# A change to a kernel

A Trainium2 kernel in raw Bass. Each change is traced through the code before it is run; then its result is given, and at the end why.

## The inputs

The reference program's inputs, by name, type and shape:

~~~text
x: float32 [6250, 256]
src: int32 [106250]
dst: int32 [106250]
edge_attr_256: float32 [106250, 256]
L0_gnn_W1: float32 [256, 256]
L0_gnn_b1: float32 [256]
L0_gnn_W2: float32 [256, 256]
L0_gnn_b2: float32 [256]
L0_mix_wq: float32 [256, 256]
L0_mix_bq: float32 [256]
L0_mix_wk: float32 [256, 256]
L0_mix_bk: float32 [256]
L0_mix_wv: float32 [256, 256]
L0_mix_bv: float32 [256]
L0_mix_wo: float32 [256, 256]
L0_mix_bo: float32 [256]
L0_ffn_Wr: float32 [256, 8]
L0_ffn_br: float32 [8]
L0_ffn_W1: float32 [8, 256, 512]
L0_ffn_b1: float32 [8, 512]
L0_ffn_W2: float32 [8, 512, 256]
L0_ffn_b2: float32 [8, 256]
L0_ffn_gamma: float32 [256]
L0_ffn_beta: float32 [256]
~~~

## The kernel

This version passes the check below. Parts that the changes do not touch are left out, as marked.

~~~python
import numpy as np
import concourse.bass as bass
from concourse import mybir
from contextlib import ExitStack
F32 = mybir.dt.float32
F32R = mybir.dt.float32r
I32 = mybir.dt.int32
U32 = mybir.dt.uint32
ALU = mybir.AluOpType
ACT = mybir.ActivationFunctionType
AX = mybir.AxisListType
N = 6250
D = 256
KC = D // 128
NE = 106250
TOK = 125
NT = N // TOK
BLK = 2 * TOK
NB = N // BLK
# ... lines 20 to 23 left out
EPS = 1e-5
SLOPE = 0.015
GRP, NG = 256, 4
SUP = GRP * NG
NSUP = -(-NE // SUP)
# ... lines 29 to 31 left out
GWIN = 32
SHIFT = 60
WIN = 160
PAD = 38
AGW = SHIFT * (NSUP - 1) + WIN
PW = SHIFT + WIN
assert NSUP % 2 == 0 and AGW >= PAD + N and N % BLK == 0
# ... lines 39 to 44 stand in the diff
    return not isinstance(b, int) or 0 <= b < n
def run_steps(eng, step, first, low, doubles, end):
    for k in range(first, low):
        step(k, k % 2)
    with eng.Fori(0, doubles) as i:
        for p in range(2):
            step(2 * i + (low + p), (low + p) % 2)
    for k in range(low + 2 * doubles, end):
        step(k, k % 2)
def three_products(pe, out, a, b, first, last):
    (ah, al), (bh, bl) = a, b
    pe.matmul(out, ah, bh, start=first, stop=False)
    pe.matmul(out, ah, bl, start=False, stop=False)
    return pe.matmul(out, al, bh, start=False, stop=last)
# ... lines 59 to 61 left out
def _build(nc, a, out, ctx):
    def sb(name, shape, dt=F32, stack=None):
        return (stack or ctx).enter_context(nc.sbuf_tensor(name, shape, dt))
    def sem(name, stack=None):
        return ctx.enter_context(nc.semaphore(name))
    ps = ctx.enter_context(nc.psum_tensor("ps", [128, 8, 512], F32))
    def bank(i, n=1):
        return ps[:, i:i + n, :].rearrange("p b n -> p (b n)")
    x = sb("x", [TOK, NT, D])
    mv = sb("mv", [TOK, NT, 2])
    rstd = sb("rstd", [TOK, NT, 1])
    half3 = sb("half3", [TOK, 1])
    nv, nh, ny, nw = (sb(n, [TOK, 2, 2, 1]) for n in ("nv", "nh", "ny", "nw"))
    ni = sb("ni", [TOK, 2, 2, 1], I32)
    mvs = sb("mvs", [TOK, 2, 2, 2])
    ident = sb("ident", [128, 128])
    ones = sb("ones", [128, 128])
    flag = sb("flag", [1, 1], I32)
    mean_t = sb("mean_t", [128, KC])
    agg_stack = ctx.enter_context(ExitStack())
    aggT = sb("aggT", [128, KC, AGW], F32, agg_stack)
    dstf = sb("dstf", [128, NSUP, 8], F32, agg_stack)
    edge_stack = ExitStack()
    ring = sb("ring", [128, 4, NG, 2 * D], F32, edge_stack)
# ... lines 86 to 90 left out
    rows = sb("rows", [128, 2, 2, D], F32, edge_stack)
    first_x = [sem(f"first_x{c}") for c in range(4)]
    x_in = [sem(f"x_in{c}") for c in range(2)]
    edges_in = [sem(f"edges_in{c}") for c in range(4)]
    edges_used = sem("edges_used")
    oh1_ready, oh2_ready = sem("oh1_ready"), sem("oh2_ready")
    rows_ps, rows_ready = sem("rows_ps"), sem("rows_ready")
    win_ps, agg_added = sem("win_ps"), sem("agg_added")
    consts = sem("consts")
    zeroed = sem("zeroed")
    EARLY = 5
    dst_in = sem("dst_in")
    dst_ready = sem("dst_ready")
# ... lines 104 to 119 left out
    def onehot1(dve, u, par):
        if due(2 * u - 2):
            dve.wait_ge(edges_used, 2 * u - 2)
        dve.tensor_tensor(
            oh1[:, par],
            rel[:, bass.ds(2 * u, 2), :].rearrange("p s c -> p (s c)").unsqueeze(2).to_broadcast([128, 16, GWIN]),
            iota[:, 0:GWIN].unsqueeze(1).to_broadcast([128, 16, GWIN]), ALU.is_equal).then_inc(oh1_ready, 1)
    def onehot2(dve, u, par):
        if due(u - 1):
            dve.wait_ge(win_ps, u - 1)
        dve.tensor_tensor(
            oh2[:, par],
            rowrel[:, bass.ds(2 * u, 2)].unsqueeze(2).to_broadcast([128, 2, WIN]),
            iota[:, 0:WIN].unsqueeze(1).to_broadcast([128, 2, WIN]), ALU.is_equal).then_inc(oh2_ready, 1)
# ... lines 134 to 145 left out
    def rows_out(act, u, par):
# ... lines 147 to 149 left out
        act.activation(rows[:, par], psR[:, :, :], ACT.Copy).then_inc(rows_ready, 1)
    def sum_windows(pe, u, par, follows):
# ... lines 152 to 156 left out
        for h in range(2):
            for f in range(KC):
                last = pe.matmul(psW[:, f, SHIFT * h:SHIFT * h + WIN], rows[:, par, h, 128 * f:128 * f + 128],
                                 oh2[:, par, h, :], start=(h == 0 and f == 0), stop=(h == 1 and f == 1),
                                 skip_group_check=True)
        last.then_inc(win_ps, 1)
    def add_window(dve, u, par):
# ... lines 164 to 166 left out
        if isinstance(u, int) and u in (0, EARLY):
            dve.wait_ge(zeroed, 1 if u == 0 else 2)
        w = aggT[:, :, bass.ds(2 * SHIFT * u, PW)]
        dve.tensor_tensor(w, w, psW[:, :, 0:PW], ALU.add).then_inc(agg_added, 1)
    root_seed, root_step = sem("root_seed"), sem("root_step")
    def root_of(par):
        return nv[:, par], nh[:, par], ni[:, par], ny[:, par], nw[:, par]
    def seed_root(dve, var, tiles_of, done):
        v, h, i, y, _ = tiles_of
        dve.tensor_scalar(v, var, EPS, None, ALU.add).then_inc(root_seed, 1)
        dve.tensor_scalar(h, var, EPS, -0.5, ALU.add, ALU.mult).then_inc(root_seed, 1)
        dve.wait_ge(root_seed, 4 * done + 1)
        dve.tensor_scalar(i, v.bitcast(I32), 1, None, ALU.logical_shift_right).then_inc(root_seed, 1)
        dve.wait_ge(root_seed, 4 * done + 3)
        dve.tensor_scalar(y.bitcast(I32), i, -1.0, MAGIC, ALU.mult, ALU.add).then_inc(root_seed, 1)
    def newton_root(pool, tiles_of, done):
        _, h, _, y, w = tiles_of
        pool.wait_ge(root_seed, 4 * done + 4)
        c = ROOT_OPS * done
        for it in range(ROOT_STEPS):
            if it:
                pool.wait_ge(root_step, c)
            pool.tensor_tensor(w, y, y, ALU.mult).then_inc(root_step, 1)
            pool.wait_ge(root_step, c + 1)
            pool.tensor_tensor(w, w, h, ALU.mult).then_inc(root_step, 1)
            pool.wait_ge(root_step, c + 2)
            pool.tensor_tensor(w, w, half3[:].unsqueeze(1).to_broadcast(w.shape), ALU.add).then_inc(root_step, 1)
            pool.wait_ge(root_step, c + 3)
            pool.tensor_tensor(y, y, w, ALU.mult).then_inc(root_step, 1)
            c = c + 4
# ... lines 197 to 216 left out
    def scratch(t, dims, shape, dt):
        flat = t[:].rearrange(dims).bitcast(dt)[:, 0:NSUP * shape]
# ... lines 219 to 230 left out
    w_in = [sem("w_in_kv"), sem("w_in_qo"), sem("b_in")]
    w_split, w_rest = sem("w_split"), sem("w_rest")
    stats, dchk = sem("stats"), sem("dchk")
    mask_ready = sem("mask_ready")
    bn1_ready, mv1_ready = sem("bn1_ready"), sem("mv1_ready")
    flag_ps, flag_set = sem("flag_ps"), sem("flag_set")
    xn_ready, xt_ps, xh_ready, xl_ready = sem("xn_ready"), sem("xt_ps"), sem("xh_ready"), sem("xl_ready")
    kv_ps, kvt_ready, ek_ready, kf_ready = (sem(n) for n in ("kv_ps", "kvt_ready", "ek_ready", "kf_ready"))
    kv_summed, kvm_f, kvm_h, kvm_l = sem("kv_summed"), sem("kvm_f"), sem("kvm_h"), sem("kvm_l")
# ... lines 240 to 244 left out
    with nc.Block() as block:
        @block.sync
        def _(sp):
            def load_x(b, par):
                if due(b - 5):
                    sp.wait_ge(bn1_ready, b - 1)
                sp.dma_start(x[:, bass.ds(2 * b, 2), :], xv[:, bass.ds(2 * b, 2), :]).then_inc(
# ... lines 252 to 268 left out
        def _(act):
# ... lines 270 to 275 left out
            act.activation(wkv[0][:], wraw[:].rearrange("p c a n -> p c (a n)"), ACT.Copy).then_inc(w_split, 1)
            def step(k, kp):
                if live(k + 1):
# ... lines 279 to 281 left out
                    act.activation(xt[0][:, 1 - kp], psT[:, :, :], ACT.Copy).then_inc(xh_ready, 1)
# ... lines 283 to 295 left out
                if isinstance(k, int) and k == 23:
                    act.wait_ge(w_in[1], 32)
                    act.activation(wq[0][:], wraw[:, :, 0, :], ACT.Copy).then_inc(w_split, 1)
                    act.activation(wo[0][:], wraw[:, :, 1, :], ACT.Copy).then_inc(w_split, 1)
# ... lines 300 to 303 left out
            act.activation(kvm[0][:], kvf, ACT.Copy).then_inc(kvm_h, 1)
        @block.gpsimd
        def _(pool):
# ... lines 307 to 321 left out
            pool.memset(aggT[:, :, 0:early], 0.0).then_inc(zeroed, 1)
# ... lines 323 to 325 left out
            def step(k, kp):
                newton_root(pool, root_of(kp), k + 4)
                if isinstance(k, int) and k == -3:
                    pool.memset(aggT[:, :, early:], 0.0).then_inc(zeroed, 1)
# ... lines 330 to 336 left out
            pool.wait_ge(kf_ready, NT)
# ... lines 338 to 342 left out
        def _(dve):
            def normalize(b, par):
                dve.wait_ge(root_step, ROOT_OPS * (b + 1))
# ... lines 346 to 353 left out
            def step(k, kp):
# ... lines 355 to 371 left out
                if live(k + 1):
                    dve.wait_ge(xh_ready, k + 2)
                    dve.tensor_tensor(xt[1][:, 1 - kp], psT[:, :, :], xt[0][:, 1 - kp].bitcast(F32),
                                      ALU.subtract).then_inc(xl_ready, 1)
# ... lines 376 to 381 left out
                if isinstance(k, int) and k == -2:
                    dve.wait_ge(w_split, 1)
                    dve.tensor_tensor(wkv[1][:], wraw[:].rearrange("p c a n -> p c (a n)"), wkv[0][:].bitcast(F32),
                                      ALU.subtract).then_inc(w_rest, 1)
                    dve.wait_ge(w_in[2], 48)
                    dve.wait_ge(consts, 5)
                if live(k - 1):
                    for t in range(2):
# ... lines 390 to 393 left out
                        dve.scalar_tensor_tensor(kf[:, 1 - kp, t, :], ek[:, t, :], 1.0, rk[:, t, :],
                                                 ALU.min, ALU.add).then_inc(kf_ready, 1)
                if live(k):
                    for t in range(2):
# ... lines 398 to 400 left out
                        dve.tensor_tensor(kvt[:, kp, t, :, 0:128], psKV[t][0:TOK, :].rearrange("p (a n) -> p a n", a=4),
                                          bkv[:], ALU.add).then_inc(kvt_ready, 1)
                if isinstance(k, int) and k == 1:
                    dve.wait_ge(flag_ps, 1)
                    dve.tensor_copy(flag[:], bank(7)[0:1, 0:1]).then_inc(flag_set, 1)
                    dve.wait_ge(dst_ready, 7)
                if isinstance(k, int) and k == 24:
                    dve.wait_ge(w_split, 3)
                    dve.tensor_tensor(wq[1][:], wraw[:, :, 0, :], wq[0][:].bitcast(F32), ALU.subtract).then_inc(w_rest, 1)
                    dve.tensor_tensor(wo[1][:], wraw[:, :, 1, :], wo[0][:].bitcast(F32), ALU.subtract).then_inc(w_rest, 1)
# ... lines 411 to 422 left out
            dve.tensor_tensor(rel[:].rearrange("p s (g j) -> p (s g) j", j=2), d4,
                              basef[:].rearrange("p s g -> p (s g)").unsqueeze(2).to_broadcast([128, NSUP * NG, 2]),
                              ALU.subtract).then_inc(dchk, 1)
            dve.tensor_tensor(rowrel[:], rowrel[:], rowoff[:], ALU.add).then_inc(dchk, 1)
# ... lines 427 to 441 left out
            dve.tensor_reduce(badsum[:], bad[:], AX.X, ALU.add).then_inc(dchk, 1)
            run_steps(dve, step, -2, 3, 9, 26)
            dve.wait_ge(kv_summed, NB)
# ... lines 445 to 452 left out
            dve.tensor_tensor(kvm[1][:], kvf, kvm[0][:].bitcast(F32), ALU.subtract).then_inc(kvm_l, 1)
        @block.tensor
        def _(pe):
            pe.wait_ge(consts, 4)
            def step(k, kp):
# ... lines 458 to 466 left out
                if isinstance(k, int) and k == 0:
                    pe.wait_ge(dchk, 9)
                    pe.matmul(bank(7)[0:1, 0:1], badsum[:], ones[:, 0:1], start=True, stop=True).then_inc(flag_ps, 1)
# ... lines 470 to 473 left out
                if live(k):
# ... lines 475 to 478 left out
                    for t in range(2):
# ... lines 480 to 483 left out
                        for c in range(KC):
                            last = three_products(pe, psKV[t][0:TOK, :],
# ... lines 486 to 490 left out
                if live(k - 1):
                    pe.wait_ge(kf_ready, 2 * k)
                    for t in range(2):
                        for c in range(KC):
                            first = isinstance(k, int) and k == 1 and t == 0 and c == 0
                            end = isinstance(k, int) and k == NB and t == 1
                            last = pe.matmul(psA[:, c, :], kf[:, 1 - kp, t, 128 * c:128 * c + 128],
                                             kvt[:, 1 - kp, t, 2 + c, :], start=first, stop=end, skip_group_check=True)
                    last.then_inc(kv_summed, 1)
            run_steps(pe, step, -4, 3, 9, 26)
    s1.close()
    s2 = ExitStack()
    eq = sb("eq", [128, KC, BLK], F32, s2)
    rq = sb("rq", [128, KC, BLK], F32, s2)
    qf = sb("qf", [128, KC, BLK], F32, s2)
    qs = [sb(f"qs{i}", [128, 2, KC, BLK], F32R, s2) for i in range(2)]
    den = sb("den", [TOK, 2, KC, 4], F32, s2)
    rden = sb("rden", [TOK, 2, KC, 4], F32, s2)
    at = sb("at", [TOK, 2, 2, D], F32, s2)
    ats = [sb(f"ats{i}", [128, 2, KC, BLK], F32R, s2) for i in range(2)]
    b_out = sb("b_out", [TOK, D], F32, s2)
    b_out2 = sb("b_out2", [TOK, D], F32, s2)
    xnb = sb("xnb", [TOK, 2, D], F32, s2)
    b2_in, b2_sum = sem("b2_in"), sem("b2_sum")
    xn2_ready, xt2_ps, xh2_ready, xl2_ready = (sem(n) for n in ("xn2_ready", "xt2_ps", "xh2_ready", "xl2_ready"))
    q_ps, eq_ready, rq_ready, q_ready, qh_ready, ql_ready = (
        sem(n) for n in ("q_ps", "eq_ready", "rq_ready", "q_ready", "qh_ready", "ql_ready"))
    att_ps, den_ready, rden_ready, at_ready, at_t, ah_ready, al_ready = (
        sem(n) for n in ("att_ps", "den_ready", "rden_ready", "at_ready", "at_t", "ah_ready", "al_ready"))
    mix_ps, xnb_ready, x_xn, x_mixed = sem("mix_ps"), sem("xnb_ready"), sem("x_xn"), sem("x_mixed")
    def halves(i):
        return bank(i)[:, 0:KC * BLK].rearrange("p (c n) -> p c n", c=KC)
    def tiles(i):
        return bank(i)[0:TOK, :].rearrange("p (t n) -> p t n", t=2)
# ... lines 525 to 527 left out
    flat = ring[:].rearrange("p s g n -> p s (g n)")
    raw3 = flat[:, 0, 0:2 * KC * D].rearrange("p (w c n) -> p w c n", w=2, c=KC)
    w1 = wq
    w2 = [t[:].rearrange("p b c n -> p (b c n)")[:, 0:KC * D].rearrange("p (c n) -> p c n", c=KC) for t in xt]
    w3_in, w3_h, w3_l = sem("w3_in"), sem("w3_h"), sem("w3_l")
    g_edges = ring[:, 1]
    g_oh = flat[:, 2, 0:8 * BLK].rearrange("p (c n) -> p c n", c=8)
    g_node = flat[:, 3, 0:BLK]
    g_in, g_ready, g_ps, g_added, g_nodes, g_zero, agg_final = (
        sem(n) for n in ("g_in", "g_ready", "g_ps", "g_added", "g_nodes", "g_zero", "agg_final"))
# ... lines 538 to 550 stand in the diff
        def _(sp):
            def step(k, kp):
                load_pair(sp, k + (2 + U0), kp)
            run_steps(sp, step, 0, 2, 9, 22)
            sp.dma_start(b1[:], a["gnn_b1"]).then_inc(b1_in, 16)
            def load(n, src):
                sp.wait_ge(g_added, n + 1)
                sp.dma_start(g_edges, src).then_inc(g_in, 16)
            general = sp.value_load(flag[0:1, 0:1], min_val=0, max_val=512)
            with sp.If(general != 0):
                with sp.Fori(0, NB) as nb:
                    with sp.Fori(0, NSUP - 1) as s:
                        load(nb * NSUP + s, e_sup[bass.ds(s, 1)].rearrange("o p g n -> (o p) g n"))
# ... lines 564 to 566 left out
        def _(act):
            act.dma_start(b_out[:], bcast(a["bo"])).then_inc(b2_in, 16)
            act.dma_start(b_out2[:], bcast(a["gnn_b2"])).then_inc(b2_in, 16)
            def step(k, kp):
                if live(k + 1):
# ... lines 572 to 574 left out
                    act.activation(xt[0][:, 1 - kp], psT, ACT.Copy).then_inc(xh2_ready, 1)
                if live(k):
# ... lines 577 to 579 left out
                    for c in range(KC):
                        act.activation(eq[:, c, :], psQ[:, c, :], ACT.Exp, bias=bq[:, c:c + 1])
                        last = act.activation(rq[:, c, :], psQ[:, c, :], ACT.Relu, bias=bq[:, c:c + 1])
                    last.then_inc(eq_ready, 1)
                if live(k - 2):
                    act.wait_ge(at_t, k - 1)
                    if due(k - 3):
                        act.wait_ge(mix_ps, k - 3)
                    act.activation(ats[0][:, kp], psO, ACT.Copy).then_inc(ah_ready, 1)
                if live(k):
                    act.wait_ge(q_ready, k + 1)
                    if due(k - 1):
                        act.wait_ge(att_ps, k - 1)
                    act.activation(qs[0][:, kp], qf[:], ACT.Copy).then_inc(qh_ready, 1)
                if live(k + 2, NPAIR - U0):
                    rows_out(act, k + (2 + U0), kp)
                if isinstance(k, int) and k == 22:
                    act.wait_ge(edges_used, 2 * NPAIR - 2)
                    act.dma_start(raw3[:, 0], a["gnn_w1t"].rearrange("(c p) n -> p c n", p=128)).then_inc(w3_in, 16)
                    act.dma_start(raw3[:, 1], a["gnn_w2t"].rearrange("(c p) n -> p c n", p=128)).then_inc(w3_in, 16)
                if isinstance(k, int) and k == 24:
                    act.wait_ge(w3_in, 32)
                    act.wait_ge(q_ps, NB)
                    act.activation(w1[0][:], raw3[:, 0], ACT.Copy).then_inc(w3_h, 1)
                    act.activation(w2[0], raw3[:, 1], ACT.Copy).then_inc(w3_h, 1)
            def step3(k, kp):
# ... lines 606 to 622 stand in the diff
                        act.wait_ge(hf_ready, k - 1)
                    for c in range(KC):
                        last = act.activation(z[kp][:, c, :], psH[kp][:, c, :], ACT.Identity, bias=b1[:, c:c + 1])
                    last.then_inc(z_ready, 1)
            run_steps(act, step, -2, 4, 7, 26)
            act.wait_ge(b1_in, 16)
            act.wait_ge(agg_final, 1)
            step3(-1, 1)
            step(26, 0)
            run_steps(act, step3, 0, 3, 10, 26)
        @block.gpsimd
        def _(pool):
            pool.wait_ge(b2_in, 32)
            pool.tensor_tensor(b_out[:], b_out[:], b_out2[:], ALU.add).then_inc(b2_sum, 1)
            pool.wait_ge(b2_sum, 1)
            def step(k, kp):
                if live(k):
# ... lines 640 to 642 left out
                    pool.tensor_tensor(xnb[:], xn[:, kp], b_out[:].unsqueeze(1).to_broadcast([TOK, 2, D]), ALU.add)\
                        .then_inc(xnb_ready, 1)
                    pool.wait_ge(xnb_ready, k + 1)
                    xb = x[:, bass.ds(2 * k, 2), :]
                    pool.tensor_tensor(xb, xb, xnb[:], ALU.add).then_inc(x_xn, 1)
                    pool.wait_ge(qh_ready, k + 1)
                    pool.tensor_tensor(qs[1][:, kp], qf[:], qs[0][:, kp].bitcast(F32), ALU.subtract)\
                        .then_inc(ql_ready, 1)
# ... lines 651 to 665 stand in the diff
                if due(b - 1):
                    dve.wait_ge(xt2_ps, b - 1)
                    dve.wait_ge(x_xn, b - 1)
                for t in range(2):
                    last = dve.tensor_scalar(xn[:, par, t, :], x[:, bass.ds(2 * b + t, 1), :].rearrange("p o d -> p (o d)"),
                                             mv[:, bass.ds(2 * b + t, 1), 0:1].rearrange("p o d -> p (o d)"),
                                             rstd[:, bass.ds(2 * b + t, 1), :].rearrange("p o d -> p (o d)"),
                                             ALU.subtract, ALU.mult)
                last.then_inc(xn2_ready, 1)
            def step(k, kp):
                if live(k + 2, NPAIR - U0):
                    onehot2(dve, k + (2 + U0), kp)
                if live(k - 2):
                    dve.wait_ge(att_ps, k - 1)
                    dve.tensor_scalar(den[:], psN[:, :, :, 128:132], 1e-6, None, ALU.add).then_inc(den_ready, 1)
# ... lines 681 to 685 left out
                    for t in range(2):
                        last = dve.tensor_tensor(
                            at[:, kp, t, :].rearrange("p (c h n) -> p c h n", c=KC, h=4),
                            psN[:, t, :, 0:128].rearrange("p c (h n) -> p c h n", h=4),
                            rden[:, t].unsqueeze(3).to_broadcast([TOK, KC, 4, HD]), ALU.mult)
# ... lines 691 to 693 left out
                if live(k + 1):
                    dve.wait_ge(xh2_ready, k + 2)
                    dve.tensor_tensor(xt[1][:, 1 - kp], psT, xt[0][:, 1 - kp].bitcast(F32),
                                      ALU.subtract).then_inc(xl2_ready, 1)
                if live(k):
# ... lines 699 to 701 left out
                    dve.scalar_tensor_tensor(qf[:], eq[:], 1.0, rq[:], ALU.min, ALU.add).then_inc(q_ready, 1)
                if live(k - 2):
                    dve.wait_ge(ah_ready, k - 1)
                    dve.tensor_tensor(ats[1][:, kp], psO, ats[0][:, kp].bitcast(F32), ALU.subtract).then_inc(al_ready, 1)
# ... lines 706 to 709 left out
                if live(k - 3):
                    dve.wait_ge(mix_ps, k - 2)
                    dve.wait_ge(x_xn, k - 2)
                    xb = x[:, bass.ds(2 * (k - 3), 2), :]
                    dve.tensor_tensor(xb, xb, psM, ALU.add).then_inc(x_mixed, 1)
                if isinstance(k, int) and k == 25:
                    for i, w in enumerate((w1, w2)):
# ... lines 717 to 738 stand in the diff
                    for t in range(2):
# ... lines 740 to 753 stand in the diff
                dve.tensor_tensor(g_oh, dstf[:, bass.ds(s, 1), :].rearrange("p s c -> p (s c)").unsqueeze(2).to_broadcast([128, 8, BLK]),
                                  g_node.unsqueeze(1).to_broadcast([128, 8, BLK]), ALU.is_equal).then_inc(g_ready, 1)
                dve.wait_ge(g_ps, n + 1)
                w = aggT[:, :, bass.ds(BLK * nb + PAD, BLK)]
                dve.tensor_tensor(w, w, psG, ALU.add).then_inc(g_added, 1)
                dve.wait_ge(g_added, n + 2)
            dve.wait_ge(g_zero, 1)
            dve.wait_ge(agg_added, NPAIR)
            general = dve.value_load(flag[0:1, 0:1], min_val=0, max_val=512)
            with dve.If(general != 0):
                dve.memset(aggT[:], 0.0).then_inc(g_added, 1)
                dve.wait_ge(g_added, 1)
                with dve.Fori(0, NB) as nb:
                    dve.tensor_scalar(g_node, g_node, float(BLK), None, ALU.add).then_inc(g_nodes, 1)
# ... lines 768 to 774 left out
            step3(1, 1)
            step(27, 1)
            run_steps(dve, step3, 2, 6, 9, 30)
        @block.tensor
        def _(pe):
            def step(k, kp):
# ... lines 781 to 789 left out
                if live(k):
# ... lines 791 to 794 left out
                    for o in range(KC):
                        for c in range(KC):
                            last = three_products(pe, psQ[:, o, :], [w[:, c, 128 * o:128 * o + 128] for w in wq],
# ... lines 798 to 814 left out
                if live(k - 3):
# ... lines 816 to 819 left out
                    for t in range(2):
                        for c in range(KC):
                            last = three_products(pe, psM[:, t, :], [w[:, 1 - kp, c, TOK * t:TOK * t + TOK] for w in ats],
                                                  [w[:, c, :] for w in wo], c == 0, c == KC - 1)
                    last.then_inc(mix_ps, 1)
                if live(k - 1):
                    pe.wait_ge(ql_ready, k)
                    if isinstance(k, int) and k == 1:
                        pe.wait_ge(kvm_l, 1)
                    for t in range(2):
                        for c in range(KC):
                            last = three_products(pe, psN[:, t, c, :],
                                                  [w[:, 1 - kp, c, TOK * t:TOK * t + TOK] for w in qs],
                                                  [w[:, c, :] for w in kvm], True, True)
                    last.then_inc(att_ps, 1)
            def step3(k, kp):
                if live(k):
                    pe.wait_ge(gl_ready, k + 1)
                    if due(k - 1):
                        pe.wait_ge(z_ready, k - 1)
# ... lines 840 to 846 stand in the diff
                    if due(k - 3):
# ... lines 848 to 854 stand in the diff
            def sums(n):
                pe.wait_ge(g_in, 16 * n + 16)
                pe.wait_ge(g_ready, n + 1)
                for f in range(KC):
                    for c in range(8):
                        o = (c % 2) * D + 128 * f
                        last = pe.matmul(psG[:, f, :], g_edges[:, c // 2, o:o + 128], g_oh[:, c, :],
# ... lines 862 to 864 left out
            with pe.If(general != 0):
                with pe.Fori(0, NB * NSUP) as n:
                    sums(n)
            pe.end_ifs()
            for k in range(END2, 28):
                step(k, k % 2)
                if k == 25:
                    pe.wait_ge(w3_l, 2)
                if k in (25, 26):
                    step3(k - 25, (k - 25) % 2)
            run_steps(pe, step3, 2, 5, 10, 27)
    s2.close()
# ... lines 877 to 884 stand in the diff
    raw1 = sb("raw1", [128, TOPK, KC, FF])
    raw2 = sb("raw2", [128, TOPK, FC, D])
    ws2 = sb("ws2", [128, TOPK, FC, D])
    e1 = [sb(f"e1{i}", [128, TOPK, KC, FF], F32R) for i in range(2)]
    e2 = [sb(f"e2{i}", [128, TOPK, FC, D], F32R) for i in range(2)]
    eb1 = sb("eb1", [128, TOPK, FC])
    eb2 = sb("eb2", [TOK, TOPK, D])
    b2w = sb("b2w", [TOK, D])
    gamma, beta = sb("gamma", [TOK, D]), sb("beta", [TOK, D])
    wr = sb("wr", [128, KC, EXP])
    br = sb("br", [1, EXP])
    r = sb("r", [1, 12, EXP])
    idx = sb("idx", [1, EXP], U32)
    wb = sb("wb", [128, TOPK])
    r_in, r_dve, r_act, r_ps = sem("r_in"), sem("r_dve"), sem("r_act"), sem("r_ps")
    idx_ready = sem("idx_ready")
# ... lines 901 to 908 stand in the diff
    g = sb("g", [128, 4, 2, BLK])
    gs = [sb(f"gs{i}", [128, 2, 8, BLK], F32R) for i in range(2)]
    z5 = sb("z5", [TOK, 2, 2, D])
    bn5 = sb("bn5", [TOK, 2, 6])
    zn = sb("zn", [TOK, 2, D])
    zg = sb("zg", [TOK, 2, D])
    o5 = sb("o5", [TOK, 2, 2, D])
    names = ("xn5_ready", "u5_ready", "xt5_ps", "xh5_ready", "xl5_ready", "f_ps", "g_act", "gh_done", "gl_done",
             "e_ps", "z5_ready", "bn5_ready", "mv5_ready", "zn_ready", "zg_ready", "x1b_ready", "o5_ready")
    (xn5_ready, u5_ready, xt5_ps, xh5_ready, xl5_ready, f_ps, g_act, gh_done, gl_done,
     e_ps, z5_ready, bn5_ready, mv5_ready, zn_ready, zg_ready, x1b_ready, o5_ready) = (sem(n) for n in names)
# ... lines 920 to 928 stand in the diff
    with nc.Block() as block:
        @block.sync
        def _(sp):
            sp.dma_start(wr[:], a["wr"].rearrange("(c p) n -> p c n", p=128)).then_inc(r_in, 16)
            sp.dma_start(br[:], a["br"]).then_inc(r_in, 16)
            sp.dma_start(gamma[:], bcast(a["gamma"])).then_inc(r_in, 16)
# ... lines 935 to 937 left out
            for i, e in enumerate(es):
                sp.dma_start(raw1[:, i], a["w1"].rearrange("e (c p) n -> e p c n", p=128)[bass.ds(e, 1)]
                             .rearrange("o p c n -> (o p) c n")).then_inc(e1_in[i], 16)
                sp.dma_start(eb1[:, i], a["b1"][bass.ds(e, 1)].rearrange("o p c -> (o p) c")).then_inc(e1_in[i], 16)
            for i, e in enumerate(es):
                sp.dma_start(raw2[:, i], a["w2"].rearrange("e (c p) n -> e p c n", p=128)[bass.ds(e, 1)]
                             .rearrange("o p c n -> (o p) c n")).then_inc(e2_in, 16)
                sp.dma_start(eb2[:, i], bcast(a["b2"][bass.ds(e, 1)].rearrange("o n -> (o n)"))).then_inc(eb_in, 16)
            def step(k, kp):
                sp.wait_ge(o5_ready, k + 1)
                sp.dma_start(ov[:, bass.ds(2 * k, 2), :], o5[:, kp]).then_inc(out_done[kp], 16)
            run_steps(sp, step, 0, 1, 12, 25)
            sp.wait_ge(out_done[0], 16 * 13)
# ... lines 951 to 957 stand in the diff
            act.wait_ge(r_dve, 11)
            act.activation(r[:, 4, :], r[:, 3, :], ACT.Exp, bias=r[:, 8, 3:4]).then_inc(r_act, 1)
            act.wait_ge(r_dve, 17)
            act.activation(r[:, 7, 0:TOPK], r[:, 6, 0:TOPK], ACT.Exp, bias=r[:, 8, 6:7]).then_inc(r_act, 1)
            act.activation(gelu_one[:, 0:1], half3[0:1, :], ACT.Gelu)
            def step(k, kp):
                if live(k):
                    for j in range(4):
# ... lines 966 to 976 left out
                        act.activation(gs[0][:, kp, 2 * j:2 * j + 2, :], g[:, j], ACT.Copy).then_inc(gh_done, 1)
                        if j == 2 and live(k + 1):
                            act.wait_ge(xt5_ps, k + 2)
                            act.activation(xs[0][:, 1 - kp], psT, ACT.Copy).then_inc(xh5_ready, 1)
                elif k == -1:
                    act.wait_ge(xt5_ps, 1)
                    act.activation(xs[0][:, 0], psT, ACT.Copy).then_inc(xh5_ready, 1)
            step(-1, 1)
            for i in range(TOPK):
                act.wait_ge(e1_in[i], 32)
                act.activation(e1[0][:, i], raw1[:, i], ACT.Copy).then_inc(e1_h, 1)
            step(0, 0)
            act.wait_ge(e2_w, 1)
            act.activation(e2[0][:], ws2[:], ACT.Copy).then_inc(e2_h, 1)
            run_steps(act, step, 1, 2, 11, 25)
        @block.gpsimd
        def _(pool):
            gb = gamma[:].unsqueeze(1).to_broadcast([TOK, 2, D])
            bb = beta[:].unsqueeze(1).to_broadcast([TOK, 2, D])
            b2 = b2w[:].unsqueeze(1).to_broadcast([TOK, 2, D])
            pool.wait_ge(b2_ready, 2)
            def step(k, kp):
                if live(k - 3):
# ... lines 1000 to 1002 left out
                    pool.tensor_tensor(zg[:], zn[:], gb, ALU.mult).then_inc(zg_ready, 1)
                if live(k - 2):
                    newton_root(pool, root_of(kp), ROOTS3 + k - 2)
                    xb = rows2(x, k - 2)
                    pool.tensor_tensor(xb, xb, bb, ALU.add).then_inc(x1b_ready, 1)
                if live(k):
# ... lines 1009 to 1011 left out
                    pool.tensor_tensor(u5[:, kp], xn5[:, kp], b2, ALU.add).then_inc(u5_ready, 1)
            run_steps(pool, step, 0, 5, 9, 28)
        @block.vector
        def _(dve):
            c = [0]
            def chained(ins):
# ... lines 1018 to 1031 stand in the diff
            dve.wait_ge(mean_ps, 1)
            dve.tensor_scalar(mean_t[:], psMean, 1.0 / (SAME * N), None, ALU.mult).then_inc(mean_out, 1)
            n = [0]
            def link(ins):
                n[0] += 1
                ins.then_inc(r_dve, 1)
                dve.wait_ge(r_dve, n[0])
            def softmax(src, dst, col, act_done, width):
                link(dve.tensor_reduce(r[:, 8, col + 1:col + 2], r[:, src, 0:width], AX.X, ALU.max))
                link(dve.tensor_scalar(r[:, 8, col:col + 1], r[:, 8, col + 1:col + 2], -1.0, None, ALU.mult))
                dve.wait_ge(r_act, act_done)
                link(dve.tensor_reduce(r[:, 8, col + 2:col + 3], r[:, src + 1, 0:width], AX.X, ALU.add))
                link(dve.reciprocal(r[:, 9, col:col + 1], r[:, 8, col + 2:col + 3]))
                link(dve.tensor_scalar(r[:, dst, 0:width], r[:, src + 1, 0:width], r[:, 9, col:col + 1], None, ALU.mult))
            dve.wait_ge(r_in, 64)
            dve.wait_ge(r_ps, 1)
            link(dve.tensor_tensor(r[:, 0, :], psRt[0:1, 0:EXP], br[:], ALU.add))
            softmax(0, 2, 0, 1, EXP)
            link(dve.tensor_scalar(r[:, 10, :], r[:, 2, :], float(N), None, ALU.mult))
            link(dve.reciprocal(r[:, 11, :], r[:, 10, :]))
            link(dve.tensor_scalar(r[:, 10, :], r[:, 11, :], CAP, 1.0, ALU.mult, ALU.min))
            dve.tensor_tensor(r[:, 3, :], r[:, 2, :], r[:, 10, :], ALU.mult).then_inc(r_ps, 1)
# ... lines 1054 to 1059 left out
            link(dve.tensor_copy(wb[:], psRt[:, 8:8 + TOPK]))
            def normalize(b, par):
# ... lines 1062 to 1064 left out
                for t in range(2):
                    n = 2 * b + t
                    last = dve.tensor_scalar(xn5[:, par, t, :], x[:, bass.ds(n, 1), :].rearrange("p o d -> p (o d)"),
                                             mv[:, bass.ds(n, 1), 0:1].rearrange("p o d -> p (o d)"),
                                             rstd[:, bass.ds(n, 1), :].rearrange("p o d -> p (o d)"),
                                             ALU.subtract, ALU.mult)
                last.then_inc(xn5_ready, 1)
            def lower_x(b, par):
                dve.wait_ge(xh5_ready, b + 1)
                dve.tensor_tensor(xs[1][:, par], psT, xs[0][:, par].bitcast(F32), ALU.subtract).then_inc(xl5_ready, 1)
            def step(k, kp):
                if live(k - 2):
# ... lines 1077 to 1080 left out
                    dve.tensor_tensor(z5[:, kp], psE, u5[:, kp], ALU.add).then_inc(z5_ready, 1)
# ... lines 1082 to 1084 left out
                    for t in range(2):
                        last = dve.bn_stats(bn5[:, t, :], z5[:, kp, t, :])
# ... lines 1087 to 1090 left out
                if live(k - 2):
                    if not live(k + 1):
                        dve.wait_ge(bn5_ready, k - 1)
                    for t in range(2):
                        last = dve.bn_aggr(mvs[:, kp, t, :], bn5[:, t, :])
                    last.then_inc(mv5_ready, 1)
                    dve.wait_ge(mv5_ready, k - 1)
                    seed_root(dve, mvs[:, kp, :, 1:2], root_of(kp), ROOTS3 + k - 2)
# ... lines 1099 to 1107 left out
            def lower_part(k, par, j):
                dve.wait_ge(gh_done, 4 * k + j + 1)
                dve.tensor_tensor(gs[1][:, par, 2 * j:2 * j + 2, :], g[:, j], gs[0][:, par, 2 * j:2 * j + 2, :].bitcast(F32),
                                  ALU.subtract).then_inc(gl_done, 1)
            def last_norm(b, par):
                dve.wait_ge(root_step, ROOT_OPS * (ROOTS3 + b + 1))
                if due(b):
                    dve.wait_ge(zg_ready, b)
                for t in range(2):
                    last = dve.tensor_scalar(zn[:, t, :], z5[:, par, t, :], mvs[:, par, t, 0:1], ny[:, par, t, :],
                                             ALU.subtract, ALU.mult)
                last.then_inc(zn_ready, 1)
            def last_sum(b, par):
# ... lines 1121 to 1124 left out
                dve.tensor_tensor(o5[:, par], zg[:], rows2(x, b), ALU.add).then_inc(o5_ready, 1)
            step(-1, 1)
            for i in range(TOPK):
                dve.wait_ge(e1_h, i + 1)
                dve.tensor_tensor(e1[1][:, i], raw1[:, i], e1[0][:, i].bitcast(F32), ALU.subtract).then_inc(e1_l, 1)
            dve.wait_ge(e2_in, 16 * TOPK)
            for i in range(TOPK):
                last = dve.tensor_scalar(ws2[:, i], raw2[:, i], wb[:, i:i + 1], None, ALU.mult)
            last.then_inc(e2_w, 1)
            dve.wait_ge(eb_in, 16 * TOPK)
            dve.tensor_scalar(b2w[:], eb2[:, 0], wb[0:TOK, 0:1], None, ALU.mult).then_inc(b2_ready, 1)
            dve.wait_ge(b2_ready, 1)
            dve.scalar_tensor_tensor(b2w[:], eb2[:, 1], wb[0:TOK, 1:2], b2w[:], ALU.mult, ALU.add).then_inc(b2_ready, 1)
            step(0, 0)
            dve.wait_ge(e2_h, 1)
            dve.tensor_tensor(e2[1][:], ws2[:], e2[0][:].bitcast(F32), ALU.subtract).then_inc(e2_l, 1)
# ... lines 1141 to 1152 stand in the diff
                pe.matmul(psMean[:, c:c + 1], xr[:, 128 * c:128 * c + 128], ones[:, 0:1], start=(c == 0), stop=False,
                          skip_group_check=True)
                last = pe.matmul(psMean[:, c:c + 1], ones[0:TOK, :], rm_sum[:, 1:2], start=False, stop=(c == KC - 1),
                                 skip_group_check=True)
            last.then_inc(mean_ps, 1)
            pe.wait_ge(r_in, 64)
            pe.wait_ge(mean_out, 1)
            for c in range(KC):
                last = pe.matmul(psRt[0:1, 0:EXP], mean_t[:, c:c + 1], wr[:, c, :], start=(c == 0), stop=(c == KC - 1))
            last.then_inc(r_ps, 1)
            pe.wait_ge(r_dve, 20)
            pe.matmul(psRt[:, 8:8 + TOPK], ones[0:1, :], r[0:1, 1, 0:TOPK], start=True, stop=True).then_inc(r_ps, 1)
# ... lines 1165 to 1173 left out
            def step(k, kp):
                if live(k):
                    pe.wait_ge(xl5_ready, k + 1)
                    for j in range(4):
                        if isinstance(k, int) and k == 0 and j % 2 == 0:
# ... lines 1179 to 1181 left out
                        for i in range(2):
                            c = 2 * j + i
                            e, f = c // FC, c % FC
                            for kc in range(KC):
                                last = three_products(pe, psF[j][:, i, :], [w[:, e, kc, 128 * f:128 * f + 128] for w in e1],
# ... lines 1187 to 1192 left out
                if isinstance(k, int) and k == 1:
                    pe.wait_ge(e2_l, 1)
                if live(k - 1):
# ... lines 1196 to 1198 left out
                    for t in range(2):
                        for c in range(8):
                            last = three_products(pe, psE[:, t, :],
# ... lines 1202 to 1204 left out
            run_steps(pe, step, -1, 2, 11, 26)
# ... lines 1206 to 1232 left out
~~~

## The check

Each version is built for the chip and then run in the instruction-level simulator with its race detector on. The run must end, and the outputs must be finite and agree with the reference within bounds. A version can fail by a data race, a semaphore race, a deadlock, NaN or inf, wrong values, a read of memory that it has not written, or a refusal by the build. The simulator fills memory that was never written with NaN and refuses most reads of bytes that still belong to an earlier tile.

## Change 1, to the kernel above

~~~diff
--- before.py
+++ after.py
@@ -39,6 +39,7 @@
 MAGIC = 1597463007.0
 ROOT_STEPS = 3
 ROOT_OPS = 4 * ROOT_STEPS
+SOON = 40
 def due(n):
     return not isinstance(n, int) or n > 0
 def live(b, n=NB):
@@ -538,13 +539,25 @@
     psG = halves(0)
     b1 = sb("b1", [128, KC], F32, s2)
     bn3 = sb("bn3", [TOK, 2, 6], F32, s2)
-    ag, z, hf, hs = qs, [eq, rq], qf, ats
+    ag, z, hf, hs = qs, [eq, rq], [qf[:], flat[:, 2, 0:KC * BLK].rearrange("p (c n) -> p c n", c=KC)], ats
     b1_in = sem("b1_in")
     gh_ready, gl_ready, h_ps, z_ready, hf_ready, hh_ready, hl_ready, y_ps = (
         sem(n) for n in ("gh_ready", "gl_ready", "h_ps", "z_ready", "hf_ready", "hh_ready", "hl_ready", "y_ps"))
     x1_ready, bn3_ready, mv3_ready, kept3 = (sem(n) for n in ("x1_ready", "bn3_ready", "mv3_ready", "kept3"))
     psH, psY = [halves(0), halves(1)], [tiles(2), tiles(3)]
+    sv, sh, sw = (sb(n, [TOK, SOON, 1], F32, s2) for n in ("sv", "sh", "sw"))
+    si = sb("si", [TOK, SOON, 1], I32, s2)
+    soon = (sv[:], sh[:], si[:], rstd[:, 0:SOON, :], sw[:])
     gdone = sb("gdone", [1, 1], F32, s2)
+    psX = bank(6)[:, 0:D]
+    SAME = 32
+    def sum_tokens(pe, first, end):
+        for t in range(first, end):
+            q = t % 4
+            last = pe.matmul(psX[SAME * q:SAME * q + SAME, :], rstd[:, t, :].to_broadcast([TOK, SAME]), x[:, t, :],
+                             start=(t < 4), stop=(t >= NT - 4), skip_group_check=True)
+        last.then_inc(xr_ps, 1)
+    xr_ps = sem("xr_ps")
     END2 = 23
     with nc.Block() as block:
         @block.sync
@@ -606,17 +619,17 @@
                 if live(k + 1):
                     if due(k):
                         act.wait_ge(h_ps, k)
-                    else:
-                        act.wait_ge(att_ps, NB)
-                    act.activation(ag[0][:, 1 - kp], aggT[:, :, bass.ds(BLK * (k + 1) + PAD, BLK)], ACT.Copy)\
+                    if isinstance(k, int) and k < 1:
+                        act.wait_ge(att_ps, NB + k)
+                    act.activation(ag[0][:, kp], aggT[:, :, bass.ds(BLK * (k + 1) + PAD, BLK)], ACT.Copy)\
                        .then_inc(gh_ready, 1)
                 if live(k - 1):
                     act.wait_ge(hf_ready, k)
                     if due(k - 2):
                         act.wait_ge(y_ps, k - 2)
-                    else:
-                        act.wait_ge(mix_ps, NB)
-                    act.activation(hs[0][:, 1 - kp], hf[:], ACT.Copy).then_inc(hh_ready, 1)
+                    if isinstance(k, int) and k < 3:
+                        act.wait_ge(mix_ps, NB + k - 2)
+                    act.activation(hs[0][:, kp], hf[1 - kp], ACT.Copy).then_inc(hh_ready, 1)
                 if live(k):
                     act.wait_ge(h_ps, k + 1)
                     if due(k - 1):
@@ -651,15 +664,20 @@
             def step3(k, kp):
                 if live(k + 1):
                     pool.wait_ge(gh_ready, k + 2)
-                    pool.tensor_tensor(ag[1][:, 1 - kp], aggT[:, :, bass.ds(BLK * (k + 1) + PAD, BLK)],
-                                       ag[0][:, 1 - kp].bitcast(F32), ALU.subtract).then_inc(gl_ready, 1)
+                    pool.tensor_tensor(ag[1][:, kp], aggT[:, :, bass.ds(BLK * (k + 1) + PAD, BLK)],
+                                       ag[0][:, kp].bitcast(F32), ALU.subtract).then_inc(gl_ready, 1)
+                if live(k - 1):
+                    pool.wait_ge(hh_ready, k)
+                    pool.tensor_tensor(hs[1][:, kp], hf[1 - kp], hs[0][:, kp].bitcast(F32),
+                                       ALU.subtract).then_inc(hl_ready, 1)
             run_steps(pool, step, -2, 4, 7, 22)
             pool.wait_ge(edges_used, 2 * NPAIR)
             pool.iota(g_node, pattern=[[1, BLK]], base=-BLK, channel_multiplier=0,
                       allow_small_or_imprecise_dtypes=True).then_inc(g_zero, 1)
             for k in range(22, NB):
                 step(k, k % 2)
-            run_steps(pool, step3, -1, 0, 12, 24)
+            run_steps(pool, step3, -1, 1, 11, 26)
+            newton_root(pool, soon, NB)
         @block.vector
         def _(dve):
             def normalize(b, par):
@@ -717,22 +735,20 @@
                         dve.wait_ge(w3_h, i + 1)
                         dve.tensor_tensor(w[1][:], raw3[:, i], w[0][:].bitcast(F32), ALU.subtract).then_inc(w3_l, 1)
             def step3(k, kp):
+                if due(k - 4):
+                    dve.wait_ge(mv3_ready, k - 4)
                 if live(k - 3):
                     dve.wait_ge(y_ps, k - 2)
                     if live(k - 4) and due(k - 3):
                         dve.wait_ge(x1_ready, k - 3)
                     xb = x[:, bass.ds(2 * (k - 3), 2), :]
                     dve.tensor_tensor(xb, xb, psY[1 - kp], ALU.add).then_inc(x1_ready, 1)
-                if live(k - 5):
-                    dve.wait_ge(mv3_ready, k - 4)
-                    dve.tensor_scalar(mv[:, bass.ds(2 * (k - 5), 2), :], mvs[:, 1 - kp], 1.0, None, ALU.mult)\
-                       .then_inc(kept3, 1)
                 if live(k - 1):
                     dve.wait_ge(z_ready, k)
-                    if due(k - 1):
-                        dve.wait_ge(hl_ready, k - 1)
+                    if due(k - 2):
+                        dve.wait_ge(hl_ready, k - 2)
                     zb = z[1 - kp][:]
-                    dve.scalar_tensor_tensor(hf[:], zb, SLOPE, zb, ALU.mult, ALU.max).then_inc(hf_ready, 1)
+                    dve.scalar_tensor_tensor(hf[1 - kp], zb, SLOPE, zb, ALU.mult, ALU.max).then_inc(hf_ready, 1)
                 if live(k - 4):
                     if not live(k - 3):
                         dve.wait_ge(x1_ready, k - 3)
@@ -740,14 +756,23 @@
                         last = dve.bn_stats(bn3[:, t, :], x[:, bass.ds(2 * (k - 4) + t, 1), :].rearrange("p o d -> p (o d)"))
                     last.then_inc(bn3_ready, 1)
                     dve.wait_ge(bn3_ready, k - 3)
-                if live(k - 1):
-                    dve.wait_ge(hh_ready, k)
-                    dve.tensor_tensor(hs[1][:, 1 - kp], hf[:], hs[0][:, 1 - kp].bitcast(F32),
-                                      ALU.subtract).then_inc(hl_ready, 1)
+                if live(k - 5):
+                    dve.tensor_scalar(mv[:, bass.ds(2 * (k - 5), 2), :], mvs[:, 1 - kp], 1.0, None, ALU.mult)\
+                       .then_inc(kept3, 1)
                 if live(k - 4):
                     for t in range(2):
                         last = dve.bn_aggr(mvs[:, kp, t, :], bn3[:, t, :])
                     last.then_inc(mv3_ready, 1)
+                if isinstance(k, int) and k == SOON // 2 + 4:
+                    dve.wait_ge(kept3, SOON // 2)
+                    dve.tensor_scalar(sv[:], mv[:, 0:SOON, 1:2], EPS, None, ALU.add).then_inc(root_seed, 1)
+                    dve.tensor_scalar(sh[:], mv[:, 0:SOON, 1:2], EPS, -0.5, ALU.add, ALU.mult).then_inc(root_seed, 1)
+                if isinstance(k, int) and k == SOON // 2 + 5:
+                    dve.wait_ge(root_seed, 4 * NB + 1)
+                    dve.tensor_scalar(si[:], sv[:].bitcast(I32), 1, None, ALU.logical_shift_right).then_inc(root_seed, 1)
+                    dve.wait_ge(root_seed, 4 * NB + 3)
+                    dve.tensor_scalar(rstd[:, 0:SOON, :].bitcast(I32), si[:], -1.0, MAGIC, ALU.mult, ALU.add)\
+                       .then_inc(root_seed, 1)
             run_steps(dve, step, -2, 4, 7, END2)
             def take(n, s, nb):
                 dve.wait_ge(g_nodes, nb + 1)
@@ -840,7 +865,7 @@
                     for o in range(KC):
                         for c in range(KC):
                             last = three_products(pe, psH[kp][:, o, :], [w[:, c, 128 * o:128 * o + 128] for w in w1],
-                                                  [w[:, kp, c, :] for w in ag], c == 0, c == KC - 1)
+                                                  [w[:, 1 - kp, c, :] for w in ag], c == 0, c == KC - 1)
                     last.then_inc(h_ps, 1)
                 if live(k - 2):
                     pe.wait_ge(hl_ready, k - 1)
@@ -848,7 +873,7 @@
                         pe.wait_ge(x1_ready, k - 3)
                     for t in range(2):
                         for c in range(KC):
-                            last = three_products(pe, psY[kp][:, t, :], [w[:, kp, c, TOK * t:TOK * t + TOK] for w in hs],
+                            last = three_products(pe, psY[kp][:, t, :], [w[:, 1 - kp, c, TOK * t:TOK * t + TOK] for w in hs],
                                                   [w[:, c, :] for w in w2], c == 0, c == KC - 1)
                     last.then_inc(y_ps, 1)
             run_steps(pe, step, -2, 4, 7, END2)
@@ -877,8 +902,9 @@
     attn_stack.close()
     edge_stack.close()
     agg_stack.close()
-    vroot, hroot, wroot, rm = (sb(n, [TOK, NT, 1]) for n in ("vroot", "hroot", "wroot", "rm"))
-    iroot = sb("iroot", [TOK, NT, 1], I32)
+    vroot, hroot, wroot = (sb(n, [TOK, NT - SOON, 1]) for n in ("vroot", "hroot", "wroot"))
+    iroot = sb("iroot", [TOK, NT - SOON, 1], I32)
+    rm = sb("rm", [TOK, NT, 1])
     rm_sum = sb("rm_sum", [TOK, 2])
     xr = sb("xr", [128, D])
     gelu_one = sb("gelu_one", [1, 2])
@@ -901,8 +927,8 @@
     e1_in = [sem(f"e1_in{i}") for i in range(TOPK)]
     e2_in, eb_in = sem("e2_in"), sem("eb_in")
     e1_h, e1_l, e2_w, e2_h, e2_l, b2_ready = (sem(n) for n in ("e1_h", "e1_l", "e2_w", "e2_h", "e2_l", "b2_ready"))
-    chain, xr_ps, xr_ready, rm_ready, mean_ps, mean_out = (
-        sem(n) for n in ("chain", "xr_ps", "xr_ready", "rm_ready", "mean_ps", "mean_out"))
+    chain, xr_ready, rm_ready, mean_ps, mean_out = (
+        sem(n) for n in ("chain", "xr_ready", "rm_ready", "mean_ps", "mean_out"))
     xn5 = sb("xn5", [TOK, 2, 2, D])
     u5 = sb("u5", [TOK, 2, 2, D])
     xs = [sb(f"xs{i}", [128, 2, KC, BLK], F32R) for i in range(2)]
@@ -920,9 +946,8 @@
     out_done = [sem(f"out_done{i}") for i in range(2)]
     psF = [halves(j) for j in range(4)]
     psT, psE = halves(4), tiles(5)
-    psX, psMean, psRt = bank(6)[:, 0:D], bank(7)[:, 0:KC], bank(7)[:, KC:KC + 16]
-    SAME = 32
-    ROOTS3 = NB
+    psMean, psRt = bank(7)[:, 0:KC], bank(7)[:, KC:KC + 16]
+    ROOTS3 = NB + 1
     ov = out.rearrange("(t p) d -> p t d", p=TOK)
     def rows2(t, b, n=2):
         return t[:, bass.ds(2 * b, n), :]
@@ -951,7 +976,7 @@
             sp.wait_ge(out_done[1], 16 * 12)
         @block.scalar
         def _(act):
-            act.wait_ge(xr_ps, 1)
+            act.wait_ge(xr_ps, 2)
             act.activation(xr[:], psX, ACT.Copy).then_inc(xr_ready, 1)
             act.wait_ge(r_dve, 3)
             act.activation(r[:, 1, :], r[:, 0, :], ACT.Exp, bias=r[:, 8, 0:1]).then_inc(r_act, 1)
@@ -1018,14 +1043,15 @@
                 c[0] += 1
                 ins.then_inc(chain, 1)
                 dve.wait_ge(chain, c[0])
-            chained(dve.tensor_scalar(vroot[:], mv[:, :, 1:2], EPS, None, ALU.add))
+            late = rstd[:, SOON:NT, :]
+            chained(dve.tensor_scalar(vroot[:], mv[:, SOON:NT, 1:2], EPS, None, ALU.add))
             chained(dve.tensor_scalar(iroot[:], vroot[:].bitcast(I32), 1, None, ALU.logical_shift_right))
-            chained(dve.tensor_scalar(rstd[:].bitcast(I32), iroot[:], -1.0, MAGIC, ALU.mult, ALU.add))
+            chained(dve.tensor_scalar(late.bitcast(I32), iroot[:], -1.0, MAGIC, ALU.mult, ALU.add))
             chained(dve.tensor_scalar(hroot[:], vroot[:], -0.5, None, ALU.mult))
             for _ in range(ROOT_STEPS):
-                chained(dve.tensor_tensor(wroot[:], rstd[:], rstd[:], ALU.mult))
+                chained(dve.tensor_tensor(wroot[:], late, late, ALU.mult))
                 chained(dve.tensor_tensor(wroot[:], wroot[:], hroot[:], ALU.mult))
-                chained(dve.scalar_tensor_tensor(rstd[:], wroot[:], 1.5, rstd[:], ALU.add, ALU.mult))
+                chained(dve.scalar_tensor_tensor(late, wroot[:], 1.5, late, ALU.add, ALU.mult))
             chained(dve.tensor_tensor(rm[:], rstd[:], mv[:, :, 0:1], ALU.mult))
             chained(dve.tensor_reduce(rm_sum[:, 0:1], rm[:].rearrange("p t o -> p (t o)"), AX.X, ALU.add))
             dve.tensor_scalar(rm_sum[:, 1:2], rm_sum[:, 0:1], -float(SAME), None, ALU.mult).then_inc(rm_ready, 1)
@@ -1141,12 +1167,10 @@
             run_steps(dve, step, 1, 5, 9, 28)
         @block.tensor
         def _(pe):
+            pe.wait_ge(root_step, ROOT_OPS * (NB + 1))
+            sum_tokens(pe, 0, SOON)
             pe.wait_ge(chain, 4 + 3 * ROOT_STEPS)
-            for t in range(NT):
-                q = t % 4
-                last = pe.matmul(psX[32 * q:32 * q + 32, :], rstd[:, t, :].to_broadcast([TOK, 32]), x[:, t, :],
-                                 start=(t < 4), stop=(t >= NT - 4), skip_group_check=True)
-            last.then_inc(xr_ps, 1)
+            sum_tokens(pe, SOON, NT)
             pe.wait_ge(xr_ready, 1)
             pe.wait_ge(rm_ready, 1)
             for c in range(KC):
~~~

### Trace

1. The diff, hunk by hunk.
   - Adds `SOON = 40`.
   - `hf` becomes two buffers (`qf` and ring slot 2). Adds `sv`, `sh`, `sw`, `si`, `soon`; moves `psX`, `SAME`, `xr_ps`; adds `sum_tokens`.
   - Scalar `step3`: slots of `ag`, `hs` flip to `kp`; first waits become `NB + k` and `NB + k - 2`.
   - Pool `step3`: same flip, takes over the `hs[1]` subtraction, runs to k = 25, then `newton_root(pool, soon, NB)`.
   - Vector `step3`: `mv3_ready` wait moves up, `hl_ready` wait is one looser, `kept3` copy moves, `hs[1]` goes, seeds at k = 24 and 25.
   - Tensor `step3`: `ag` and `hs` read at `1 - kp`.
   - Third block: short root buffers, `xr_ps` to 2, `ROOTS3 = NB + 1`, `late`, `sum_tokens` in two parts.

2. Slots of `ag`. Scalar at k writes batch k+1 into slot k%2, so batch b sits in (b-1)%2. The matmul at k reads batch k in `1 - kp`, which agrees. `ag` is `qs`, where attention batch b sits in b%2. At k=-1 slot 1 is written: its last holder is attention batch 23, done at `att_ps` 24 = NB-1. At k=0 slot 0 held batch 24, done at 25. At k=1 `h_ps` 1 frees batch 0's slot 1; at k=23 `h_ps` 23 frees batch 22's slot. Pool writes `ag[1]` only after `gh_ready`, so it inherits these orders.

3. Slots of `hs`. Scalar at k writes batch k-1 in slot k%2; the matmul at k reads batch k-2, written at k-1, in `1 - kp`. `hs` is `ats`, with mix batch b in b%2. k=1 waits `mix_ps` 24 for batch 23; k=2 waits 25 for batch 24; k=3 waits `y_ps` 1, the end of GNN batch 0 in slot 1. k=25 waits 23, the end of batch 22. Pool's `hs[1]` follows `hh_ready` and so the same waits.

4. Is `hf[1]` free? Ring slot 2 holds 2048 floats; 500 are used, clear of `raw3` in slot 0, `g_edges` in slot 1 and `g_node` in slot 3. It overlaps `g_oh`, whose reads Vector awaits through `g_ps` in the general path. The last edges there belong to an earlier tensor queue item than `win_ps` 52, and Vector's `agg_added, NPAIR` wait comes after the last `add_window`. The Trainium skill's TensorE page states that matmuls complete in program order, so those reads are finished. The inner wait of `add_window` is left out; its read of `psW` after `win_ps` is what the names show.

5. Overwriting of `hf`. Vector at k=1 writes `hf[0]`, at 2 `hf[1]`, at 3 `hf[0]` after `hl_ready` 1. That increment is Pool's batch 0 subtraction, itself after `hh_ready` 1, Scalar's read. At k=25 it waits 23, for batch 22 in the same buffer. First `hf[0]` = `qf`: Vector waits `z_ready` 1, which descends from `gl_ready` 1, queued on Pool after its last `qf` read. Each write has its readers behind it.

6. Does the moved `hl` close a cycle? Pool k needs `gh_ready` k+2 and `hh_ready` k, both Scalar step k. Scalar k needs `h_ps` k+1 (tensor step k), `hf_ready` k (Vector step k), `y_ps` k-2 (tensor k-1). Vector k needs `z_ready` k (Scalar k-1), `y_ps` k-2, `hl_ready` k-2 (Pool k-2). Tensor k needs `gl_ready` k+1 and `hl_ready` k-1, both Pool k-1. Every edge goes to an earlier step or downward within one. Start-up: tensor `step(25)` gives `att_ps` 25, `step(26)` gives `mix_ps` 24, `step(27)` gives 25; Scalar's k=1 needs only 24, k=2 needs 25, and tensor `step(27)` precedes `step3(2)`. Pool's range is -1, 0, pairs 1..22, then 23..25: the k=25 step gives `hl_ready` 25, which tensor k=26 awaits. No cycle.

7. Did removed Vector work carry an order for PSUM? Batch 0's `psY` write was behind Vector `step3(1)` through `hl_ready`. It is now behind it through `hf_ready` 1, Scalar, then Pool. Same Vector point, so reads in Vector `step(26)` still precede.

8. Statistics. At k the `mv3_ready` k-4 wait covers `bn_aggr` from step k-1 (batch k-5), both for the `kept3` read of `mvs[:, 1 - kp]` and for `bn_stats` reusing `bn3`. `bn_aggr` writes slot `kp`, not the slot just copied. At k=29 the wait is 25, the total. Reached.

9. Seeds. Vector runs 2..5, pairs 6..23, integers 24..29, so k=24 and 25 are integers. At k=24 `kept3` reaches 20 in that step: batches 0..19, tiles 0..39, exactly `SOON`. `root_seed` stands at 100; `sv`, `sh` make 102, and the k=25 waits of 101 and 103 cover `sv` and `si`. The Trainium skill calls Vector strict FIFO, so 101 can only be `sv` first. 104 follows the rstd seed. Old rstd readers printed in block two are Vector's `normalize`, which is over by then.

10. Pool root: awaits 104, starts c = 300, ends 312. 25 earlier roots come from `k + 4` in block one, matching the old `ROOTS3 = NB`. Shapes are [125,40,1], and `half3` broadcasts to it. No engine but Pool, in the root itself, awaits `root_step` in block two, so no cycle. `ROOTS3` = 26 then waits `root_seed` 105 and `root_step` from 312: consistent.

11. Third block. Tensor awaits 312 before tiles 0..39. Vector writes only `rstd[:, 40:50]` meanwhile, disjoint bytes. `chain` 13 = 4 + 9 covers the late tiles. Starts fall on t<4, stops on t≥46, so both parts form one group per quadrant; Scalar awaits `xr_ps` 2, reading after tile 49.

12. Vector's `rm` reads Pool's `rstd[:, 0:40]` without a `root_step` wait. Is that open? Only the block's end lies between. The kernel places third-block buffers such as `vroot` over memory just freed by `s2` and other stacks, and reads `mv` from the k=29 `kept3` write with no wait of its own. Reuse of such memory on another engine needs the block end to be a completion fence across engines, the `mv` read needs only Vector's own completion there, and the earlier kernel passed with them. Pool's root lies inside the block, so the fence covers it.

13. Space and names. Growth in `s2` is 4 × 160 = 640 bytes per partition; the full total cannot be formed with allocation lines left out. `xr_ps` is bound before `sum_tokens` runs, and the five-name tuple matches. Pool's new operands are all SBUF, legal for it.

14. Forecast: no fault followed to failure. The riskiest access is `rm` on Pool-made rstd, closed by the fence at the end of `with nc.Block()`; next is `hf[1]` in ring slot 2, closed by `agg_added, NPAIR` and `hl_ready, k - 2`. Residual doubt lies in the unseen space total. A pass is expected.

Verdict before the run: it passes the check (chance of passing: 82 in 100).

### Result

The version passed the check.

## Why change 1 passed

A near version failed with a data race:

~~~text
RaceCondition: Single-core race (core 0)
WRITE(bn3) without proper synchronization with prior op READ(bn3) which is DVE instruction #866, but this WRITE is only synchronized with DVE instructions through #865.
Prior Instruction I-3120 : DVE BNStatsAggregate wait:S[bn3_ready]>=1 out=[dt.float32@mvs_set:[[8, 125], [1, 2]]] in=[dt.float32@bn3_set:[[12, 125], [1, 6]]] 
Current Instruction I-3128 : DVE BNStats out=[dt.float32@bn3_set:[[12, 125], [1, 6]]] in=[dt.float32@x_set+512:[[12800, 125], [1, 256]]] 
~~~

From that version to this one:

~~~diff
--- before.py
+++ after.py
@@ -736,4 +736,6 @@
                         dve.tensor_tensor(w[1][:], raw3[:, i], w[0][:].bitcast(F32), ALU.subtract).then_inc(w3_l, 1)
             def step3(k, kp):
+                if due(k - 4):
+                    dve.wait_ge(mv3_ready, k - 4)
                 if live(k - 3):
                     dve.wait_ge(y_ps, k - 2)
@@ -756,5 +758,4 @@
                     dve.wait_ge(bn3_ready, k - 3)
                 if live(k - 5):
-                    dve.wait_ge(mv3_ready, k - 4)
                     dve.tensor_scalar(mv[:, bass.ds(2 * (k - 5), 2), :], mvs[:, 1 - kp], 1.0, None, ALU.mult)\
                        .then_inc(kept3, 1)
~~~

The place most easily broken is the single-buffered `bn3`. At step k, `bn_stats` overwrites it, while `bn_aggr` at step k-1 read it. The old kernel had `dve.wait_ge(mv3_ready, k - 4)` ahead of `bn_stats`, in the block that copies to `mv`. The change moves that copy below `bn_stats`, so its wait could not simply travel along.

The near version let it travel. The message shows an aggregate with `S[bn3_ready]>=1`, batch 0 at k=4, as #866. The later BNStats reads `x_set+512`, which is 2·256, batch 1 at k=5. Its synchronization reaches only #865.

In the passing version, `if due(k - 4): dve.wait_ge(mv3_ready, k - 4)` opens `step3`: k=5 waits for 1, k=29 for 25, each the increment of step k-1's last `bn_aggr`. The same wait covers the copy's read of `mvs[:, 1 - kp]`.

The deciding rule comes from the message: Vector program order alone does not order this write after the read. The VectorE page warns that DRAIN does not make a same-engine read after a write safe; it states no rule for this write after a read. Harm on a chip from the near version is not run.

The trace in hindsight. The forecast was right. Step 8 decided it: it pairs the `mv3_ready` wait with "`bn_stats` reusing `bn3`", the near version's fault. Step 8 leaves out the previous step's copy, which read the slot `kp` that `bn_aggr` now overwrites; the wait on step k-1's `bn_aggr`, queued after that copy, orders it too. Steps resting on left-out lines: 4 (52 for `NPAIR`, and the wait in `add_window`), 7 (Vector `step(26)`), 9 (the first block's seeds, for `root_seed` at 100) and 10 (Pool's range in the first block). Step 12 rests on the block end as a fence, a guess about the builder. The pass settles those doubts, and step 13's space total, for the build and checker only.

To carry over. When work that carries a semaphore wait moves within a step, list every later instruction that the wait also protected, such as the next write to a single-buffered scratch tile on the same Vector queue.
